# A change to a kernel

A Trainium2 kernel in Tile for eight cores. Each change is traced through the code before it is run; then its result is given, and at the end why.

## The inputs

From the reference program:

~~~python
kernel_name = 'mk_adj_preln_d1_adj_r2_a7ce50'
_drawn_inputs = setup_float32
def setup_float32(seed: int=0):
    np.random.seed(seed)
    _w = jnp.asarray
    def _rec_inputs():
        import jax
        import jax.numpy as jnp
        _gk = jax.random.key(0)
        x = -0.0005207 + 1.001 * jax.random.normal(jax.random.fold_in(_gk, 1), (8192, 128), jnp.float32)
        _w = (1.0 + jnp.arange(8192, dtype=jnp.float32)) ** (-0.5)
        _w = _w / _w.mean()
        _pij = jnp.clip(0.000488281 * _w[:, None] * _w[None, :], 0.0, 1.0)
        _a = jax.random.uniform(jax.random.fold_in(_gk, 2), (8192, 8192)) < _pij
        _a = jnp.logical_or(_a, jnp.eye(8192, dtype=bool))
        _af = _a.astype(jnp.float32)
        _af = _af * jax.random.uniform(jax.random.fold_in(_gk, 3), (8192, 8192), jnp.float32, 0.05, 1)
        adj = _af
        return (x, adj)
    x, adj = _rec_inputs()
    def _L0_gnn_setup():
        import jax, jax.numpy as jnp
        import numpy as np
        N = 4096
        D_IN = 128
        D_OUT = 128
        key = jax.random.key(0)
        k1, k2, k3 = jax.random.split(key, 3)
        x = jax.random.normal(k1, (N, D_IN), dtype=jnp.float32)
        adj = jax.random.uniform(k2, (N, N), dtype=jnp.float32)
        W = jax.random.normal(k3, (D_OUT, D_IN), dtype=jnp.float32) * (1.0 / np.sqrt(D_IN))
        return {'x': x, 'adj': adj, 'W': W}
    _L0_gnn_all = _L0_gnn_setup()
    _L0_gnn_in = {k: v for k, v in _L0_gnn_all.items() if k in ('W',)}
    del _L0_gnn_all
    return {'x': x, 'adj': adj, 'L0_gnn_W': _L0_gnn_in['W']}
def setup_float32(seed=0):
    import zlib
    import numpy as np
    out = dict(_drawn_inputs(seed))
    spreads = {}
    factors = {}
    for name, (base, spread) in spreads.items():
        noise = np.random.default_rng([zlib.crc32(name.encode()), seed]).standard_normal(out[name].shape)
        drawn = base * np.exp(spread * noise) if base else spread * noise
        out[name] = jnp.asarray(drawn.astype(out[name].dtype))
    for name, factor in factors.items():
        out[name] = (out[name] * factor).astype(out[name].dtype)
    return out
def setup_inputs():
    return {k: jnp.asarray(v).astype(jnp.bfloat16) for k, v in setup_float32(0).items()}
~~~

## The kernel

This version passes the check below.

~~~python
import concourse.bass as bass
import concourse.tile as tile
from concourse import mybir
from concourse.kernels.custom_comms.operand import get_peer_info
from concourse.libnrt import ArmIdentity
BF = mybir.dt.bfloat16
F32 = mybir.dt.float32
AF = mybir.ActivationFunctionType
ALU = mybir.AluOpType
ET = mybir.EngineType
GROUPS = [list(range(8))]
PE_SUMS = (0, 1)
SPLIT = 5
ADDED = (5, 7)
FIRST = (0, 0, 0, 3, 4, 4, 6)
CORE_OF = {ArmIdentity(k, n=128).logical: ArmIdentity(k, n=128).pa for k in range(128)}
def input_shard_spec():
    rows = (("core_a", "core_b", "hbm"), None)
    return {"adj": rows, "x": rows}
def kernel(tc, ins, outs):
    nc = tc.nc
    adj, x, W, out = ins["adj"], ins["x"], ins["L0_gnn_W"], outs[0]
    adj_v = adj.rearrange(
        "(kk a ii par) (b c) -> kk par a b ii c", kk=4, a=4, ii=32, par=2, b=4
    )
    x_v = x.rearrange("(kk p par) d -> p kk (par d)", kk=4, p=128, par=2)
    out_v = out.rearrange("(r kk p par) d -> kk p r (par d)", r=8, kk=4, p=128, par=2)
    with (
        tc.sbuf_pool(name="sb", bufs=1) as sb,
        tc.psum_pool(name="ps", bufs=1) as ps,
    ):
        T = [
            [sb.tile([128, 32 // m, 4, 32], F32, name=f"T{n}_{q}") for q in range(m)]
            for n, m in enumerate((1, 1, 1, 1, 1, 1, 1, 2))
        ]
        tsend = sb.tile([128, 8, 128], BF, name="tsend")
        tall = [sb.tile([128, 8, 128], BF, name=f"tall{g}") for g in range(8)]
        gath = [sb.tile([128, 8, 256], BF, name=f"gath{k}") for k in range(4)]
        R = sb.tile([128, 72], F32, name="R")
        identb = sb.tile([128, 128], BF, name="identb")
        onesq = sb.tile([128, 128], BF, name="onesq")
        sel = sb.tile([128, 32], F32, name="sel")
        onesb = sb.tile([128, 1], BF, name="onesb")
        zer = sb.tile([128, 256], BF, name="zer")
        xs = sb.tile([128, 8, 128], BF, name="xs")
        wsb = sb.tile([64, 2, 128], BF, name="wsb")
        wT = sb.tile([128, 128], BF, name="wT")
        ssb = sb.tile([128, 8, 128], F32, name="ssb")
        h = sb.tile([128, 8, 128], BF, name="h")
        hT = sb.tile([128, 8, 128], BF, name="hT")
        sd = sb.tile([128, 8], F32, name="sd")
        stats = sb.tile([128, 8, 6], F32, name="stats")
        mv = sb.tile([128, 8, 2], F32, name="mv")
        rstd = sb.tile([128, 8], F32, name="rstd")
        nmr = sb.tile([128, 8], F32, name="nmr")
        eps = sb.tile([128, 1], F32, name="eps")
        dinv = sb.tile([128, 8], F32, name="dinv")
        ring = [sb.tile([128, 2048], BF, name=f"nat{k}") for k in range(5)]
        tok = sb.tile([1, 1], BF, name="tok")
        junkA = sb.tile([128, 2048], BF, name="junkA")
        junkD = sb.tile([128, 2048], BF, name="junkD")
        wsum = sb.tile([128, 8, 128], F32, name="wsum")
        whi = h
        wlo = hT
        acc = [ps.tile([128, 2 if k < 2 else 1, 128], F32, name=f"acc{k}") for k in range(6)]
        def acc_of(n):
            k, q = ((0, 0), (1, 0), (2, 0), (3, 0), (0, 1), (1, 1), (4, 0), (5, 0))[n]
            return acc[k][:, q, :]
        nc.vector.memset(eps[:], 1e-5)
        nc.vector.memset(onesb[:], 1.0)
        nc.vector.memset(zer[:], 0.0)
        nc.gpsimd.memset(onesq[:], 1.0)
        nc.gpsimd.affine_select(out=identb[:], in_=onesq[:], pattern=[[1, 128]], base=0,
                                channel_multiplier=-1, compare_op=ALU.is_equal, fill=0.0)
        nc.gpsimd.tensor_tensor(sel[:], identb[:, 0:32], identb[:, 32:64], ALU.add)
        for q in (2, 3):
            nc.gpsimd.tensor_tensor(sel[:], sel[:], identb[:, 32 * q : 32 * q + 32], ALU.add)
        shared = [t[:] for t in tall] + [t[:, 1:8, :] for t in gath]
        with tc.collective(replica_groups=GROUPS, shared_outs=shared, sems=9) as cc:
            with tc.manual_schedule(engines={ET.PE, ET.DVE, ET.Activation, ET.SP, ET.Pool}):
                nats = {}
                gate = {4 * m + 7 - (m >= SPLIT): m for m in range(2, 7)}
                gate.update({11: 0, 14: 1})
                state = {"next": 5, "freed": -1, "sent": set()}
                def advance(freed=None):
                    if freed is not None:
                        state["freed"] = freed
                    while state["next"] < 32 and state["next"] - 5 <= state["freed"]:
                        k = state["next"]
                        if k in gate and gate[k] not in state["sent"]:
                            return
                        load(k // 4, k % 4)
                        state["next"] += 1
                def load(n, a):
                    t = ring[(4 * n + a) % 5]
                    nats[n, a] = t
                    src = adj_v[n // 2, n % 2, a]
                    if n > SPLIT and a == 2:
                        pieces = ((0, 0, 1024), (1024, 1024, 1024))
                    elif a < 3 or n < SPLIT:
                        pieces = ((0, 0, 2048),)
                    elif n > SPLIT:
                        pieces = ((0, 0, 512), (512, 1024, 512), (1024, 512, 512), (1536, 1536, 512))
                    else:
                        pieces = ((0, 0, 1024), (1024, 1024, 512), (1536, 1536, 512))
                    for to, c, w in pieces:
                        nc.sync.dma_start(out=t[:, to : to + w], in_=src[:, :, c : c + w])
                def tr(n, a, halves=(0, 1)):
                    if n < 7 and len(halves) == 2:
                        runs = [(0, 32)]
                    else:
                        runs = [(16 * q, 16 * q + 16) for q in halves]
                    for lo, hi in runs:
                        dst = T[7][lo // 16][:, :, a, :] if n == 7 else T[n][0][:, lo:hi, a, :]
                        if n > SPLIT and a == 3:
                            for z in range(lo // 16, hi // 16):
                                src = nats[n, a][:, 1024 * z : 1024 * z + 1024].bitcast(F32).rearrange(
                                    "p (h k j) -> p k h j", h=2, j=16)
                                dz = dst[:, 16 * z - lo : 16 * z - lo + 16]
                                nc.vector.transpose(dz.rearrange("p k (h j) -> p k h j", h=2), src)
                            continue
                        src = nats[n, a][:].bitcast(F32).rearrange(
                            "p (h k j) -> p k h j", h=2, j=16)
                        nc.vector.transpose(dst.rearrange("p k (h j) -> p k h j", h=2), src[:, lo:hi])
                parts = {}
                def sum_on(eng, n, a, lo=0, hi=2048):
                    c = sum(len(v) for v in parts.values())
                    parts.setdefault((n, a), []).append(c)
                    col = R[:, c : c + 1]
                    if eng is nc.vector:
                        nc.vector.tensor_scalar(junkD[:, lo:hi], nats[n, a][:, lo:hi], 1.0, None,
                                                ALU.mult, ALU.add, accum_out=col)
                    else:
                        nc.scalar.activation(junkA[:, lo:hi], nats[n, a][:, lo:hi], AF.Copy, accum_out=col)
                def digest(n, a):
                    if n in PE_SUMS:
                        tr(n, a)
                    elif n == 7 and a == 1:
                        tr(n, a)
                        sum_on(nc.scalar, n, a, 0, 1024)
                        sum_on(nc.vector, n, a, 1024, 2048)
                    elif a < 2:
                        tr(n, a)
                        sum_on(nc.scalar, n, a)
                    elif n < SPLIT and a == 2:
                        sum_on(nc.scalar, n, a, 0, 1280)
                        tr(n, a)
                        sum_on(nc.vector, n, a, 1280, 2048)
                    elif n < SPLIT:
                        sum_on(nc.scalar, n, a, 0, 512)
                        sum_on(nc.vector, n, a, 512, 2048)
                        tr(n, a)
                    elif n == 7 and a == 2:
                        sum_on(nc.scalar, n, a, 0, 768)
                        sum_on(nc.vector, n, a, 768, 1024)
                        tr(n, a, (0,))
                        sum_on(nc.scalar, n, a, 1024, 1792)
                        sum_on(nc.vector, n, a, 1792, 2048)
                    elif n == 7:
                        tr(n, a, (0,))
                        sum_on(nc.scalar, n, a, 0, 512)
                        sum_on(nc.vector, n, a, 512, 1024)
                        sum_on(nc.vector, n, a, 1024, 1536)
                        sum_on(nc.scalar, n, a, 1536, 2048)
                        tr(7, 2, (1,))
                    elif a == 2 and n == SPLIT:
                        sum_on(nc.scalar, n, a, 0, 1088)
                        sum_on(nc.vector, n, a, 1088, 2048)
                        tr(n, a)
                    elif a == 2:
                        sum_on(nc.vector, n, a, 0, 1024)
                        sum_on(nc.scalar, n, a, 1024, 2048)
                        tr(n, a, (0,))
                    elif n == SPLIT:
                        sum_on(nc.vector, n, a, 0, 1024)
                        sum_on(nc.scalar, n, a, 1024, 1536)
                        sum_on(nc.vector, n, a, 1536, 2048)
                        tr(n, a, (0,))
                    else:
                        tr(n, a, (0,))
                        sum_on(nc.scalar, n, a, 0, 1024)
                        sum_on(nc.vector, n, a, 1024, 1536)
                        sum_on(nc.vector, n, a, 1536, 2048)
                        tr(n, a, (1,))
                def support():
                    for n in range(8):
                        nc.vector.bn_stats(stats[:, n, :], xs[:, n, :])
                    for n in range(8):
                        nc.vector.bn_aggr(mv[:, n, :], stats[:, n, :])
                    nc.scalar.activation(rstd[:], mv[:, :, 1], AF.Sqrt, bias=eps[:])
                    nc.vector.reciprocal(rstd[:], rstd[:])
                    nc.vector.tensor_tensor(nmr[:], mv[:, :, 0], rstd[:], ALU.mult)
                    nc.vector.tensor_scalar(nmr[:], nmr[:], -1.0, None, ALU.mult)
                    for n in range(8):
                        nc.scalar.activation(
                            h[:, n, :], xs[:, n, :], AF.Relu,
                            bias=nmr[:, n : n + 1], scale=rstd[:, n : n + 1],
                        )
                    pw = ps.tile([128, 2, 64], BF, name="pw", tag="m0")
                    for q in range(2):
                        nc.tensor.transpose(pw[:, q, :], wsb[:, q, :], identb[0:64, 0:64])
                    nc.scalar.copy(wT[:].rearrange("p (o q) -> p q o", q=2), pw[:])
                    ph = ps.tile([128, 8, 128], BF, name="ph", tag="m1")
                    for n in range(8):
                        nc.tensor.transpose(ph[:, n, :], h[:, n, :], identb)
                    nc.scalar.copy(hT[:], ph[:])
                    for half in range(2):
                        psup = ps.tile([128, 4, 128], F32, name="psup", tag=f"m{half}")
                        for q in range(4):
                            nc.tensor.matmul(psup[:, q, :], hT[:, 4 * half + q, :], wT[:],
                                             start=True, stop=True)
                        nc.scalar.copy(ssb[:, 4 * half : 4 * half + 4, :], psup[:])
                pdeg = {}
                def block(n, k, par):
                    w = 32 // len(T[n])
                    tb = T[n][k // w][:].bitcast(BF).rearrange(
                        "p k a (ii par) -> p k par (a ii)", par=2)
                    return tb[:, k % w, par, :]
                def deg_mm(n):
                    pd = ps.tile([128, 1], F32, name="pd", tag="m1")
                    pdeg[n] = pd
                    if n in PE_SUMS:
                        for k in range(32):
                            for par in range(2):
                                nc.tensor.matmul(pd[:], block(n, k, par), onesb[:],
                                                 start=(k + par == 0), stop=(k + par == 32))
                        return
                    for q in range(max(len(parts[n, a]) for a in range(4))):
                        for a in range(4):
                            cols = parts[n, a]
                            if q < len(cols):
                                nc.tensor.matmul(pd[32 * a : 32 * a + 32, :], sel[:],
                                                 R[:, cols[q] : cols[q] + 1],
                                                 start=q == 0, stop=q == len(cols) - 1)
                def deg_tail(n):
                    nc.scalar.activation(sd[:, n : n + 1], pdeg[n][:], AF.Sqrt, bias=1.0)
                    nc.vector.reciprocal(dinv[:, n : n + 1], sd[:, n : n + 1])
                    nc.vector.tensor_scalar(tsend[:, n, :], ssb[:, n, :],
                                            dinv[:, n : n + 1], None, ALU.mult)
                    inc = cc.remote_dma_broadcast_einops(
                        tall[n][:], tsend[:, n, :], remote_sem=cc.sems[n],
                        repeat="R (q p) f -> S (R p) q f",
                        sizes={"p": 16})
                    for k in (k for k, m in gate.items() if m == n):
                        nc.vector.tensor_copy(tok[:], ring[k % 5][0:1, 0:1])
                        state["sent"].add(n)
                    if n in ADDED:
                        nc.gpsimd.tensor_scalar(wsum[:, n, :], tsend[:, n, :], dinv[:, n : n + 1],
                                                None, ALU.mult)
                        nc.gpsimd.tensor_tensor(wsum[:, n, :], wsum[:, n, :], xs[:, n, :], ALU.add)
                    else:
                        nc.gpsimd.tensor_scalar(wsum[:, n, :], xs[:, n, :], sd[:, n : n + 1], None,
                                                ALU.mult)
                        nc.gpsimd.tensor_tensor(wsum[:, n, :], wsum[:, n, :], tsend[:, n, :], ALU.add)
                        nc.gpsimd.tensor_copy(whi[:, n, :], wsum[:, n, :])
                        nc.gpsimd.tensor_tensor(wlo[:, n, :], wsum[:, n, :], whi[:, n, :], ALU.subtract)
                    cc.wait_inc(cc.sems[n], inc, acquire=[tall[n][:]])
                def init_acc():
                    for k in range(6):
                        nc.tensor.matmul(acc[k][:].rearrange("p a d -> p (a d)"), identb[:],
                                         zer[:, : 256 if k < 2 else 128], start=True, stop=False, skip_group_check=True)
                def pairs(n, g, qs=range(8)):
                    for q in qs:
                        nc.tensor.matmul(acc_of(n), block(n, 8 * (g // 2) + q, g % 2),
                                         tall[g][:, q, :],
                                         start=False, stop=False, skip_group_check=True)
                def own_term(n):
                    if n in ADDED:
                        return
                    for w in (whi, wlo):
                        nc.tensor.matmul(acc_of(n), identb[:], w[:, n, :],
                                         start=False, stop=False, skip_group_check=True)
                def finish(n):
                    res = gath[n // 2][:, 0, 128 * (n % 2) : 128 * (n % 2) + 128]
                    if n in ADDED:
                        nc.vector.scalar_tensor_tensor(wsum[:, n, :], acc_of(n), dinv[:, n : n + 1],
                                                       wsum[:, n, :], ALU.mult, ALU.add)
                        nc.vector.tensor_tensor(res, wsum[:, n, :], xs[:, n, :], ALU.max)
                        return
                    nc.vector.scalar_tensor_tensor(
                        res, acc_of(n), dinv[:, n : n + 1], xs[:, n, :], ALU.mult, ALU.max)
                load(0, 0)
                nc.scalar.dma_start(out=xs[:].rearrange("p (kk pp) d -> p kk (pp d)", kk=4), in_=x_v)
                nc.scalar.dma_start(out=wsb[:], in_=W.rearrange("(p q) d -> p q d", q=2))
                for k in range(1, 5):
                    load(k // 4, k % 4)
                digest(0, 0)
                support()
                init_acc()
                for n in range(8):
                    for a in range(4):
                        if n + a > 0:
                            digest(n, a)
                        if n < SPLIT or a < 2 or n == SPLIT and a == 2:
                            advance(4 * n + a)
                        if n > 0 and n - 1 in PE_SUMS and a == 2:
                            deg_tail(n - 1)
                            advance()
                    if n == 7:
                        break
                    first = FIRST[n]
                    for i in range(first):
                        pairs(i, n - 1)
                    if n == 5:
                        pairs(4, 4, range(7))
                    if n == 6:
                        pairs(6, 0, range(6))
                    deg_mm(n)
                    if n == 5:
                        pairs(4, 4, range(7, 8))
                    if n == 6:
                        pairs(6, 0, range(6, 8))
                    if n not in PE_SUMS:
                        deg_tail(n)
                    advance()
                    if n >= SPLIT:
                        tr(n, 3 if n == SPLIT else 2, (1,))
                        advance(4 * n + 3)
                    late = n < 3
                    if not late:
                        for i in range(first + (n == 5), n):
                            pairs(i, n - 1)
                    for g in range(n == 6, n - 1 if late else n):
                        pairs(n, g)
                    if late and n:
                        for i in range(n + 1):
                            pairs(i, n - 1)
                    if n > 0:
                        own_term(n - 1)
                for i in range(6):
                    pairs(i, 6)
                own_term(6)
                pairs(6, 6)
                pairs(7, 0, range(5))
                deg_mm(7)
                deg_tail(7)
                tr(7, 3, (1,))
                pairs(7, 0, range(5, 8))
                for g in range(1, 4):
                    pairs(7, g)
                pairs(7, 4)
                for i in range(6):
                    pairs(i, 7)
                    finish(i)
                for g in (5, 6, 7):
                    pairs(7, g)
                finish(7)
                pairs(6, 7)
                finish(6)
            for arm in tc.SwitchCoreId([ET.Pool, ET.SP], n=128):
                rank = arm.logical % 8
                if rank == 0:
                    steps = ("own", 0), ("own", 1), ("near", 0), ("far", 0), ("own", 2), ("near", 1)
                    steps += ("far", 1), ("near", 2), ("far", 2), ("own", 3), ("near", 3), ("far", 3)
                    for who, kp in steps:
                        r = {"own": slice(0, 1), "near": slice(1, 4), "far": slice(4, 8)}[who]
                        got = {"near": 3 * 16, "far": 4 * 8}
                        if who in got:
                            sem = cc.sems[(0, 1, 2, 3, 4, 5, 6, 8)[kp + 4 * (who == "far")]]
                            cc.wait_inc(sem, got[who], acquire=[gath[kp][:, r, :]])
                        nc.sync.dma_start(out=out_v[kp][:, r, :], in_=gath[kp][:, r, :])
                    continue
                for kp in range(4):
                    to = get_peer_info(arm.pa, CORE_OF[arm.logical - rank])
                    cc.remote_dma(gath[kp][:, rank, :], gath[kp][:, 0, :],
                                  remote_sem=cc.sems[(0, 1, 2, 3, 4, 5, 6, 8)[kp + 4 * (rank > 3)]], pid=to.peer_pid,
                                  routing_id=to.peer_routing_id, dma_engine_mask=to.peer_dma_mask)
~~~

## The check

Each version is built for the chip and then run in the instruction-level simulator with its race detector on. The run must end, and the outputs must be finite and agree with the reference within bounds. A version can fail by a data race, a semaphore race, a deadlock, NaN or inf, wrong values, a read of memory that it has not written, or a refusal by the build. The simulator fills memory that was never written with NaN and refuses most reads of bytes that still belong to an earlier tile. Tile gives a tile its slot at its first write; tiles of one tag take their slots in the order in which the code first writes them, while other ready work may be reordered; a deadlock over slots is found when the kernel is built.

## Change 1, to the kernel above

~~~diff
--- before.py
+++ after.py
@@ -59,6 +59,7 @@
         tok = sb.tile([1, 1], BF, name="tok")
         junkA = sb.tile([128, 2048], BF, name="junkA")
         junkD = sb.tile([128, 2048], BF, name="junkD")
+        junkP = sb.tile([128, 2048], BF, name="junkP")
         wsum = sb.tile([128, 8, 128], F32, name="wsum")
         whi = h
         wlo = hT
@@ -81,7 +82,7 @@
                 nats = {}
                 gate = {4 * m + 7 - (m >= SPLIT): m for m in range(2, 7)}
                 gate.update({11: 0, 14: 1})
-                state = {"next": 5, "freed": -1, "sent": set()}
+                state = {"next": 5, "freed": -1, "col": 0, "sent": set()}
                 def advance(freed=None):
                     if freed is not None:
                         state["freed"] = freed
@@ -124,21 +125,31 @@
                         nc.vector.transpose(dst.rearrange("p k (h j) -> p k h j", h=2), src[:, lo:hi])
                 parts = {}
                 def sum_on(eng, n, a, lo=0, hi=2048):
-                    c = sum(len(v) for v in parts.values())
+                    c = state["col"]
+                    state["col"] += 1
                     parts.setdefault((n, a), []).append(c)
                     col = R[:, c : c + 1]
                     if eng is nc.vector:
                         nc.vector.tensor_scalar(junkD[:, lo:hi], nats[n, a][:, lo:hi], 1.0, None,
                                                 ALU.mult, ALU.add, accum_out=col)
+                    elif eng is nc.gpsimd:
+                        nc.gpsimd.tensor_scalar(junkP[:, lo:hi], nats[n, a][:, lo:hi], 1.0, None,
+                                                ALU.mult, ALU.add, accum_out=col)
                     else:
                         nc.scalar.activation(junkA[:, lo:hi], nats[n, a][:, lo:hi], AF.Copy, accum_out=col)
+                def gather_cols(n, a):
+                    cols = parts[n, a]
+                    for c in cols[1:]:
+                        nc.gpsimd.tensor_tensor(R[:, cols[0] : cols[0] + 1], R[:, cols[0] : cols[0] + 1],
+                                                R[:, c : c + 1], ALU.add)
+                    parts[n, a] = cols[:1]
                 def digest(n, a):
                     if n in PE_SUMS:
                         tr(n, a)
                     elif n == 7 and a == 1:
                         tr(n, a)
                         sum_on(nc.scalar, n, a, 0, 1024)
-                        sum_on(nc.vector, n, a, 1024, 2048)
+                        sum_on(nc.gpsimd, n, a, 1024, 2048)
                     elif a < 2:
                         tr(n, a)
                         sum_on(nc.scalar, n, a)
@@ -154,14 +165,17 @@
                         sum_on(nc.scalar, n, a, 0, 768)
                         sum_on(nc.vector, n, a, 768, 1024)
                         tr(n, a, (0,))
-                        sum_on(nc.scalar, n, a, 1024, 1792)
-                        sum_on(nc.vector, n, a, 1792, 2048)
+                        sum_on(nc.scalar, n, a, 1024, 1536)
+                        sum_on(nc.vector, n, a, 1536, 2048)
+                        gather_cols(n, a)
                     elif n == 7:
                         tr(n, a, (0,))
                         sum_on(nc.scalar, n, a, 0, 512)
-                        sum_on(nc.vector, n, a, 512, 1024)
+                        sum_on(nc.gpsimd, n, a, 512, 1024)
+                        gather_cols(n, a)
                         sum_on(nc.vector, n, a, 1024, 1536)
-                        sum_on(nc.scalar, n, a, 1536, 2048)
+                        sum_on(nc.scalar, n, a, 1536, 1856)
+                        sum_on(nc.vector, n, a, 1856, 2048)
                         tr(7, 2, (1,))
                     elif a == 2 and n == SPLIT:
                         sum_on(nc.scalar, n, a, 0, 1088)
~~~

### Trace

1. The diff, hunk by hunk.
 - Hunk 1 adds the SBUF tile `junkP`, `[128, 2048]` BF, to pool `sb` (bufs=1).
 - Hunk 2 adds `"col": 0` to `state`.
 - Hunk 3 replaces the column count in `sum_on` by `state["col"]`. It adds a Pool branch, `nc.gpsimd.tensor_scalar(junkP..., accum_out=col)`, and `gather_cols`, which folds the columns of `R` on Pool and shortens `parts[n, a]`. It also moves half of the sum (7, 1) to Pool.
 - Hunk 4 resplits (7, 2) at 1536 and folds its columns. In (7, 3) one piece goes to Pool, two columns are folded, and the last piece is split at 1856.
 - No PSUM bank, semaphore or DMA is altered.

2. Column numbering. `R` is `[128, 72]`, so columns 0 to 71 exist.
 - Sums start at n=2, since n=0 and n=1 are in `PE_SUMS`.
 - Each of n=2, 3, 4 takes 1+1+2+2 = 6 columns, 0 to 17 in all.
 - n=5 takes 1+1+2+3 = 7, columns 18 to 24. n=6 takes 1+1+2+3 = 7, columns 25 to 31.
 - n=7 takes 1, then 2, then 4, then 5: column 32; 33 and 34; 35 to 38; 39 to 43.
 - The last column, 43, is inside 72. Would the old `sum(len(v) ...)` reuse columns after a fold? It would, but `state["col"] += 1` never goes back, so no live column is overwritten.

3. Coverage of the sums in n=7.
 - (7, 1): 0–1024 and 1024–2048.
 - (7, 2): 0–768, 768–1024, 1024–1536, 1536–2048.
 - (7, 3): 0–512, 512–1024, 1024–1536, 1536–1856, 1856–2048.
 - Each row half-open, with no gap and no overlap. For a=3 the pieces are loaded permuted in `load`, but a row sum does not depend on order.

4. Does `deg_mm(7)` still see every column once?
 - `gather_cols(7, 2)` adds 36, 37 and 38 into 35 and leaves `[35]`.
 - `gather_cols(7, 3)` runs when the list is `[39, 40]`, adds 40 into 39 and leaves `[39]`. Later `sum_on` calls append to that new list: `parts.setdefault((n, a), []).append(c)` fetches the stored slice, giving `[39, 41, 42, 43]`.
 - The loop runs q = 0 to 3. a=0 and a=2 have one matmul, with start and stop both true. a=1 has two and a=3 has four, start at q=0 and stop at q=3.
 - Each a writes its own quadrant `pd[32*a : 32*a+32]`, and the Trainium skill on PSUM makes the clear go per bank and quadrant, so the groups stay apart. The degree is complete.

5. Ordering of the folds. Column 35 is written by ACT, 36 by DVE, 37 by ACT, 38 by DVE, then read and written on Pool, then read by PE. These are tracked tile accesses of `R`; `manual_schedule` fixes queue order and the printed code already relies on dependency waits there, as when ACT and DVE columns feed the PE. The three chained adds on Pool touch the same partitions each. No unordered pair is visible.
 - `junkP` is write-only and only Pool writes it, at 1024–2048 and 512–1024. Nothing reads it.
 - The ring slots: (7, 1) is entry 29, slot 4; (7, 3) is entry 31, slot 1. The loads stop at entry 31, so no reload follows these Pool reads. `tok` gates name entries up to 30 (`4*6+7-1`), which stand before the n=7 digests.

6. Could Pool's extra work close a wait cycle? Pool's queue at that point holds the `wsum` work of n=6, issued in `deg_tail(6)` before `digest(7, ...)`. Its inputs come from DVE, and the new sums wait on loads and on ACT and DVE columns issued earlier. No earlier instruction waits on a later Pool result; `deg_mm(7)` follows all of them.

7. Operand legality on Pool. `R`, `nats` and `junkP` are all SBUF, so the PSUM ban does not apply. An accumulator output on a Pool `tensor_scalar` is new in this kernel: the old Pool calls use `None` for the second operand and have no `accum_out`. The Trainium skill describes the accumulator for the Vector engine and for ScalarE, and does not say whether Pool has one for this instruction. That stays open as a second place for a refusal.

8. Space for `junkP`: is there room for 2048 × 2 = 4096 more bytes per partition? Bytes per partition, small tiles padded to 32:
 - `T`: each n holds 32·4·32·4 = 16384, eight give 131072 (n=7 as two of 8192).
 - `tsend` 2048, `tall` 8·2048 = 16384, `gath` 4·4096 = 16384: running 165888.
 - `R` 288, `identb` 256, `onesq` 256, `sel` 128, `onesb` 32, `zer` 512: 167360.
 - `xs` 2048, `wsb` 512, `wT` 256, `ssb` 4096, `h` 2048, `hT` 2048: 178368.
 - `sd` 32, `stats` 192, `mv` 64, `rstd` 32, `nmr` 32, `eps` 32, `dinv` 32: 178784.
 - `ring` 5·4096 = 20480: 199264. `tok` 32: 199296.
 - `junkA` 4096, `junkD` 4096, `wsum` 4096: 211584.
 - `junkP` 4096: 215680.

9. The limit. The Trainium skill on SBUF gives 224 KiB active per partition less 16 KiB of DMA-descriptor scratch, about 208 KiB. The kernel before the change holds 211584 and leaves about 1,200. With `junkP` it holds 215680, which is about 2,800 over.
 - Does anything share or release space? The pool has `bufs=1`, each tile has its own name and so its own tag, and the pool stays open throughout. `whi = h` and `wlo = hT` are already counted once. `junkP` takes a slot of its own, while every other tile of the pool keeps its own. Nothing returns the missing bytes, about 2,800. The margin is small against a limit stated as approximate, but the overrun exceeds any padding in the sum.

10. Weighing. The arithmetic, column indices, PSUM groups and ordering of the change hold. The SBUF total exceeds the usable partition by about 2,800 bytes on every schedule, and that is met at build, before any run. A Pool accumulator output is a further possible refusal of the same kind. The forecast is a build refusal for lack of SBUF space; a pass would need the scratch carveout to be smaller than stated.

Verdict before the run: the build refuses it (chance of passing: 9 in 100).

### Result

The version was refused by the build.

~~~text
AssertionError: tensor_scalar on nc.gpsimd: accum_out (TensorScalarCacheReduce) is a Vector-engine-only form (neuron-cc: NCC_IBIR766); use nc.vector.tensor_scalar
~~~

## Trying a fix

Step 7 left this refusal open: hunk 3's `nc.gpsimd.tensor_scalar` passes `accum_out`, which the message calls Vector-engine-only, NCC_IBIR766 being neuron-cc's number. The (7, 1) and (7, 3) pieces must stay on Pool without it; F32 halving adds supply that. Step 9's possible space overrun is mended too, through dead `ssb` columns.

~~~diff
--- before.py
+++ after.py
@@ -60,5 +60,5 @@
         junkA = sb.tile([128, 2048], BF, name="junkA")
         junkD = sb.tile([128, 2048], BF, name="junkD")
-        junkP = sb.tile([128, 2048], BF, name="junkP")
+        junkP = ssb
         wsum = sb.tile([128, 8, 128], F32, name="wsum")
         whi = h
@@ -134,6 +134,12 @@
                                                 ALU.mult, ALU.add, accum_out=col)
                     elif eng is nc.gpsimd:
-                        nc.gpsimd.tensor_scalar(junkP[:, lo:hi], nats[n, a][:, lo:hi], 1.0, None,
-                                                ALU.mult, ALU.add, accum_out=col)
+                        w = (hi - lo) // 2
+                        s = junkP[:].rearrange("p n d -> p (n d)")
+                        nc.gpsimd.tensor_tensor(s[:, 0:w], nats[n, a][:, lo : lo + w],
+                                                nats[n, a][:, lo + w : hi], ALU.add)
+                        while w > 1:
+                            w //= 2
+                            dst = col if w == 1 else s[:, 0:w]
+                            nc.gpsimd.tensor_tensor(dst, s[:, 0:w], s[:, w : 2 * w], ALU.add)
                     else:
                         nc.scalar.activation(junkA[:, lo:hi], nats[n, a][:, lo:hi], AF.Copy, accum_out=col)
~~~

No Pool instruction asks for an accumulator any more. Widths 1024 and 512 halve evenly to one column of `R`, in F32. The scratch is at most 512 elements of `ssb`, rows 0 to 3, last read in `deg_tail(3)`; row 7 stays intact. The space total returns to the passing kernel's 211584. The remaining risk is a hidden fault in the longer Pool queue or the column folds; a pass is likely. Chance of passing: 85 in 100.

The patched version passed the check.

The run confirms that Pool can form both sums by F32 halving adds; the patched version was not run on a chip. The patch cures the fault for the check and keeps both sums and the folds on Pool. It gives up the separate tile `junkP` and turns two Pool calls into 10 and 9 adds. The edit to `junkP` was not tested alone, so the space overrun is not proven.

## Why change 1 failed

An engine may have the plain form of an instruction without the accumulating one. The message gives that rule for `tensor_scalar`: its accumulator form belongs to the Vector engine. The older Pool `tensor_scalar` calls on `wsum` carry no `accum_out`, and `sum_on` put every piece on `nc.vector` or `nc.scalar`; that protected these lines before the change. Plain Pool `tensor_tensor` adds, in `gather_cols` too, build.

On a chip. The build refuses this version, so no program exists and nothing reaches a chip.

The trace in hindsight. The refusal was forecast chiefly from SBUF space, which is not what the message reports. The true cause stands in step 7 as an open doubt: "An accumulator output on a Pool `tensor_scalar` is new in this kernel". The result settles it.

Steps 8 and 9 recount correctly: 211584 bytes before, 215680 with `junkP`, against about 208 KiB. Whether that overrun is refused too was not run: the patched version puts the scratch in `ssb`, so it does not have this second suspicion.

Step 10 ranks the Pool accumulator as only "a further possible refusal", but it is the refusal reported. Step 10 also says that "a pass would need the scratch carveout to be smaller than stated"; that would not have been enough, since the reported refusal does not turn on space.

Step 6 is false in "Its inputs come from DVE": for n = 6 the `wsum` work also reads `sd`, written by `nc.scalar.activation`, and `xs`, filled by DMA. Its finding of no cycle is unaffected.

Step 4 is loose in "start at q=0 and stop at q=3": that holds for a = 3, while a = 1, with two columns, stops at q = 1. The degree is still complete.

To carry over. When a change moves a reduction to another engine, check that this engine has the accumulating form of the instruction, separately from the plain form; here `tensor_scalar` exists on Pool but its `accum_out` form is refused.
